# Splitting expert 0's first gather of h rows around the last chunk's store, with retuned PE warm-up matmuls

A Trainium2 kernel in raw Bass, reviewed for correctness before it was run.

## The reference

~~~python
import numpy as np
import jax
import jax.numpy as jnp
def _softmax(x, axis=-1):
    return jax.nn.softmax(x, axis=axis)
def _gelu(x):
    return jax.nn.gelu(x, approximate=True)
def _silu(x):
    return jax.nn.silu(x)
def _sigmoid(x):
    return jax.nn.sigmoid(x)
def _layernorm(x, axis=-1, eps=1e-05):
    m = jnp.mean(x, axis=axis, keepdims=True)
    v = jnp.var(x, axis=axis, keepdims=True)
    return (x - m) / jnp.sqrt(v + eps)
def _scatter_add(tgt, idx, src, axis=0):
    return tgt.at[idx].add(src)
def _segment_sum(src, seg, n):
    return jax.ops.segment_sum(src, seg, n)
kernel_name = 'mk_adaln_ffn_d1_seqx_r2_eb3615'
def setup_inputs(seed: int=0):
    np.random.seed(seed)
    _w = jnp.asarray
    def _rec_inputs():
        import jax
        import jax.numpy as jnp
        _rk = jax.random.key(seed)
        x = -0.0003929 + 0.9999 * jax.random.normal(jax.random.fold_in(_rk, 1), (4, 1024, 512), jnp.float32)
        _lenS = 1024 - jax.random.randint(jax.random.fold_in(_rk, 7), (4,), 0, max(1, 1024 // 4) + 1, jnp.int32)
        _lenS2 = 1024 - jax.random.randint(jax.random.fold_in(_rk, 8), (4,), 0, max(1, 1024 // 4) + 1, jnp.int32)
        itok_B_0_63 = jax.random.randint(jax.random.fold_in(_rk, 11), (4,), 0, 64, jnp.int32)
        return (x, itok_B_0_63)
    x, itok_B_0_63 = _rec_inputs()
    def _L0_cond_setup():
        import jax, jax.numpy as jnp
        import numpy as np
        NUM_CATEGORIES = 64
        INPUT_DIM = 512
        HIDDEN_DIM = 512
        B = 128
        S = 64
        key = jax.random.key(seed)
        kx, kc, kw = jax.random.split(key, 3)
        x = jax.random.normal(kx, (B, S, INPUT_DIM), dtype=jnp.float32)
        cat_ids = jax.random.randint(kc, (B,), 0, NUM_CATEGORIES, dtype=jnp.int32)
        W = 0.02 * jax.random.normal(kw, (NUM_CATEGORIES, INPUT_DIM, HIDDEN_DIM), dtype=jnp.float32)
        b = jnp.zeros((NUM_CATEGORIES, HIDDEN_DIM), dtype=jnp.float32)
        return {'x': x, 'cat_ids': cat_ids, 'W': W, 'b': b}
    _L0_cond_all = _L0_cond_setup()
    _L0_cond_in = {k: v for k, v in _L0_cond_all.items() if k in ('W', 'b')}
    del _L0_cond_all
    def _L0_ffn_setup():
        import math
        import jax, jax.numpy as jnp
        import numpy as np
        B, S, D, F, E = (8, 1024, 512, 2048, 8)
        CAPACITY_FACTOR = 1.0
        key = jax.random.key(seed)
        k1, k2, k3, k4 = jax.random.split(key, 4)
        x = jax.random.normal(k1, (B, S, D), dtype=jnp.float32)
        Wr = jax.random.normal(k2, (D, E), dtype=jnp.float32) * (1.0 / math.sqrt(D))
        W1 = jax.random.normal(k3, (E, D, F), dtype=jnp.float32) * (1.0 / math.sqrt(D))
        W2 = jax.random.normal(k4, (E, F, D), dtype=jnp.float32) * (1.0 / math.sqrt(F))
        return {'x': x, 'Wr': Wr, 'W1': W1, 'W2': W2}
    _L0_ffn_all = _L0_ffn_setup()
    _L0_ffn_in = {k: v for k, v in _L0_ffn_all.items() if k in ('Wr', 'W1', 'W2')}
    del _L0_ffn_all
    return {'x': x, 'itok_B_0_63': itok_B_0_63, 'L0_cond_W': _L0_cond_in['W'], 'L0_cond_b': _L0_cond_in['b'], 'L0_ffn_Wr': _L0_ffn_in['Wr'], 'L0_ffn_W1': _L0_ffn_in['W1'], 'L0_ffn_W2': _L0_ffn_in['W2']}
def reference(x, itok_B_0_63, L0_cond_W, L0_cond_b, L0_ffn_Wr, L0_ffn_W1, L0_ffn_W2):
    import jax
    import jax.numpy as jnp
    def _L0_cond_ref(x, cat_ids, W, b):
        import jax, jax.numpy as jnp
        import numpy as np
        NUM_CATEGORIES = 64
        INPUT_DIM = 512
        HIDDEN_DIM = 512
        B = 128
        S = 64
        selected_W = W[cat_ids]
        selected_b = b[cat_ids]
        out = jnp.einsum('bsd,bdh->bsh', x, selected_W) + selected_b[:, None, :]
        return out
    def _L0_ffn_ref(x, Wr, W1, W2):
        import math
        import jax, jax.numpy as jnp
        import numpy as np
        B, S, D, F, E = (8, 1024, 512, 2048, 8)
        CAPACITY_FACTOR = 1.0
        b, s, d = x.shape
        t = b * s
        cap = max(math.ceil(t * CAPACITY_FACTOR / E), 1)
        xf = x.reshape(t, d)
        probs = jax.nn.softmax(xf.astype(jnp.float32) @ Wr, axis=-1)
        eidx = jnp.argmax(probs, axis=-1)
        p_tok = jnp.take_along_axis(probs, eidx[:, None], axis=1)[:, 0]
        onehot = jax.nn.one_hot(eidx, E, dtype=jnp.int32)
        rank_all = jnp.cumsum(onehot, axis=0) - onehot
        rank = jnp.take_along_axis(rank_all, eidx[:, None], axis=1)[:, 0]
        keep = rank < cap
        slot = jnp.where(keep, rank, cap)
        dispatch = jnp.zeros((E, cap + 1), dtype=jnp.int32).at[eidx, slot].set(jnp.arange(t, dtype=jnp.int32))
        valid = jnp.zeros((E, cap + 1), dtype=bool).at[eidx, slot].set(keep)
        dispatch = dispatch[:, :cap]
        valid = valid[:, :cap]
        xe = xf[dispatch]
        h = jnp.maximum(jnp.einsum('ecd,edf->ecf', xe, W1), 0.0)
        ye = jnp.einsum('ecf,efd->ecd', h, W2)
        pe = p_tok[dispatch]
        ye = ye * (pe * valid.astype(ye.dtype))[:, :, None]
        y = jnp.zeros((t, d), dtype=x.dtype).at[dispatch.reshape(-1)].add(ye.reshape(E * cap, d).astype(x.dtype))
        return y.reshape(b, s, d)
    x = x + _L0_ffn_ref(_L0_cond_ref(x, itok_B_0_63, L0_cond_W, L0_cond_b), L0_ffn_Wr, L0_ffn_W1, L0_ffn_W2)
    return x
_drawn_inputs = setup_inputs
def setup_inputs(seed=0):
    import zlib
    import numpy as np
    out = dict(_drawn_inputs(seed))
    spreads = {'L0_cond_b': (0.0, 0.1)}
    factors = {}
    for name, (base, spread) in spreads.items():
        noise = np.random.default_rng([zlib.crc32(name.encode()), seed]).standard_normal(out[name].shape)
        drawn = base * np.exp(spread * noise) if base else spread * noise
        out[name] = jnp.asarray(drawn.astype(out[name].dtype))
    for name, factor in factors.items():
        out[name] = (out[name] * factor).astype(out[name].dtype)
    return out
~~~

## The kernel before

This version passed the check below.

Parts that the change does not touch are left out, as marked.

~~~python
import concourse.bass as bass
from concourse import mybir
from contextlib import ExitStack
def moe_kernel(nc, x, x_t, cat, cond_w, cond_wt, cond_b, cond_br, w_r, w_1, w_2, out, h_rows):
    f32, f32r = mybir.dt.float32, mybir.dt.float32r
    bf16, f16, u32 = mybir.dt.bfloat16, mybir.dt.float16, mybir.dt.uint32
    ALU = mybir.AluOpType
    ACTF = mybir.ActivationFunctionType
    AX = mybir.AxisListType
    P = 128
    TOKENS, D = x.shape
    E = w_r.shape[1]
    F = w_1.shape[2]
    CATS = cond_w.shape[0]
    BATCH = cat.shape[1]
    CAP = TOKENS // E
    DK = D // P
    CH = 512
    TPC = CH // P
    NCH = TOKENS // CH
    NT = TOKENS // P
    CPB = NCH // BATCH
    SB = CAP // P
    FT = F // P
    QF = CH // P
    QN = F // CH
    HB = 2 * QF
    HI, LO = 0, 1
    TPB = TPC * CPB
    G = 32
    M_TURN = [4, 9, 14, 19]
    M_SUM = [5, 10, 15, 20]
    ROUTE = [6, 7, 11, 12, 16, 17, 21, 22]
    CHOOSE = [8, 13, 18, 23]
    PLACE = [9, 14, 19, 25]
    FILL = [11, 16, 21, 27]
    SPLIT_X = [None, None] + [(TPC * (c - 1), TPC * (c - 1) + 1) for c in range(2, NCH)]
    SPLIT_W = [None] + [tuple(2 * TPC * b - n for n in (3, 3, 2, 1)) for b in range(1, BATCH)]
    KEEP_FIRST, KEEP_GATHER, KEEP_BLOCK = 14, 20, 2
    SPLIT_W1 = [NT - 8, NT - 5]
    TURN = {2 * QF - 1: (0, 1), 3 * QF - 1: (2, 3)}
    Q = 6
    SKIP = 2 * TOKENS
    G = 32
    NG = CAP // G
    NQ = P // G
    ctx = ExitStack()
    with ctx:
        def sb(name, shape, dt):
            return ctx.enter_context(nc.sbuf_tensor(name, shape, dt))
        def sem(name):
            return ctx.enter_context(nc.semaphore(name))
        stage = sb("stage", [P, 4, DK, CH], f32)
        with nc.sbuf_tensor("x_more", [P, 2, DK, CH], f32) as x_more:
            pass
        w1s = [sb(f"w1_split{n}", [P, 2, DK, CH], f32r) for n in (1, 0)][::-1]
        w2s = sb("w2_split", [P, 2, 2, DK, CH], f32r)
        xts = sb("xt_split", [P, 4, 2, DK, CH], f32r)
        x_in = [stage[:, 2, :, :], stage[:, 3, :, :], x_more[:, 0, :, :], x_more[:, 1, :, :]]
        hts = xts[:, 2:4, :, :, :].rearrange("p c a (h r) n -> p (c a h) r n", r=2)
        rows = sb("rows", [P, 2, TPC, D], f32)
        b_rows = sb("b_rows", [P, BATCH, D], f32)
        select = sb("select", [P, TPB, CAP], bf16)
        logits_t = sb("logits_t", [P, CPB, P], f32)
        m_rows = sb("m_rows", [P, P], f32)
        ident = sb("ident", [P, P], f32)
        iota_c = sb("iota_c", [P, CAP], f16)
        before = sb("before", [P, P], bf16)
        ones = sb("ones", [P, P], bf16)
        wr32 = sb("wr32", [P, DK, G], f32)
        m32 = sb("m32", [P, 2, DK, G], f32)
        b_col = sb("b_col", [P, BATCH, DK], f32)
        cat_sb = sb("cat_sb", [1, BATCH], mybir.dt.int32)
        bias_g = sb("bias_g", [P, 2], f32)
        zeros = sb("zeros", [P, CH], bf16)
        first_e = sb("first_e", [P, TPB, E], f32)
        top = sb("top", [P, TPB], f32)
        diff = sb("diff", [P, TPB, E], f32)
        score = sb("score", [P, TPB, E], f32)
        best = sb("best", [P, TPB], f32)
        onehot = sb("onehot", [P, TPB, E], bf16)
        count = sb("count", [P, 2, E], bf16)
        added = sb("added", [P, E], f32)
        expo = sb("expo", [P, TPB, E], f32)
        total = sb("total", [P, TPB], f32)
        prob = sb("prob", [P, TPB], f32)
        rest = sb("rest", [P, TPB], f32)
        payload = sb("payload", [P, NT, Q], bf16)
        packed = sb("packed", [P, TPB, E, Q], bf16)
        ranks = sb("ranks", [P, TPB, E], f32)
        place_all = sb("place_all", [P, NT], f32)
        drop_f = sb("drop_f", [P, NT], f32)
        drop_all = sb("drop_all", [P, NT], u32)
        table = sb("table", [P, SB, E, Q], f32)
        tok_f = sb("tok_f", [P, E, SB], f32)
        hole = sb("hole", [P, E, SB], f32)
        tok_all = sb("tok_all", [P, E, SB], u32)
        put_all = sb("put_all", [P, E, SB], u32)
        p_low = sb("p_low", [P, E, SB], f32)
        part = sb("part", [P, 1], f32)
        spread_w = sb("spread_w", [P, NQ, NQ, G], f32)
        idx_all = sb("idx_all", [P, E, NG], u32)
        p_all = sb("p_all", [P, E, SB], f32)
        p_cur = sb("p_cur", [P, SB], f32)
        y_ps = ctx.enter_context(nc.psum_tensor("y_ps", [P, SB, D], f32))
        acc_ps = ctx.enter_context(nc.psum_tensor("acc_ps", [P, 2, CH], f32))
        tp_ps = ctx.enter_context(nc.psum_tensor("tp_ps", [P, 2, CH], f32))
        cond_ps = [acc_ps[:, 0, :], acc_ps[:, 1, :], tp_ps[:, 1, :]]
        def cond_bank(n):
            return y_ps[:, 3, :] if n == TPC - 1 else cond_ps[n if n < TPC else (n - TPC) % 3]
        table_ps = y_ps[:, 0, 0:SB * E * Q].rearrange("p (s n) -> p s n", s=SB)
        turned_ps = y_ps[:, 1, 0:CPB * P].rearrange("p (c n) -> p c n", c=CPB)
        tok_ps = y_ps[:, 1, 0:CPB * P].rearrange("p (t g) -> p t g", t=TPB)[:, :, 0:E]
        rank_ps = y_ps[:, 2, 0:TPB * E]
        idx_ps = y_ps[:, 1, 0:NQ * E * SB].rearrange("p (q e s) -> p q e s", q=NQ, e=E)
        m_ps = y_ps[:, 3, 0:P]
        bias_ps = y_ps[:, 3, P:P + 1]
        turn_ps = tp_ps[:, 0, 0:P]
        s_cat = sem("cat_loaded")
        s_const = sem("small_loaded")
        s_wr0 = sem("wr_zeroed")
        s_brow = [sem(f"bias_rows{b}_loaded") for b in range(BATCH)]
        s_x0 = [sem(f"first_xt_block{k}") for k in range(DK)]
        s_w0 = [sem(f"first_cond_block{k}") for k in range(DK)]
        s_stage = [sem(f"stage{n}_full") for n in range(4)]
        s_xin = [s_stage[2], s_stage[3], sem("xt_in2_full"), sem("xt_in3_full")]
        s_mask = sem("masks_made")
# ... lines 128 to 166 left out
        s_y = sem("y_ps_read")
        s_hg = [sem(f"h_gathered{n}") for n in range(SB)]
        s_rows = sem("h_rows_here")
        s_xg = sem("x_gathered")
        s_put = sem("scattered")
        A_LOADS = [BATCH, BATCH - 1, 1, 2]
        w1_v = w_1.rearrange("e (k p) f -> p e k f", p=P)
        w2_v = w_2.rearrange("e (q k p) d -> p (e q) k d", p=P, k=DK)
        xt_v = x_t.rearrange("(k p) n -> p k n", p=P)
        h_parts = h_rows.rearrange("n (a d) -> (n a) d", a=NQ)
        h_quart = rows[:, 0, :, :].rearrange("p t d -> p (t d)")
        x_v = x.rearrange("(e t p) d -> p e t d", p=P, t=BATCH)
        h_v = h_rows.rearrange("(c t p) d -> p c t d", p=P, t=TPC)
        block = ctx.enter_context(nc.Block(no_gpsimd_drain=True))
        @block.sync
        def _(sp):
            def load_w1(e, q, slot):
                sp.dma_start(stage[:, slot, :, :],
                             w1_v[:, bass.ds(e, 1), :, q * CH:(q + 1) * CH].rearrange("p o k f -> p (o k) f")
                             ).then_inc(s_stage[slot], 16)
            def load_w2(n, slot):
                sp.dma_start(stage[:, 2 + slot, :, :],
                             w2_v[:, bass.ds(n, 1), :, :].rearrange("p o k d -> p (o k) d")
                             ).then_inc(s_stage[2 + slot], 16)
            sp.dma_start(cat_sb[0:1, :], cat).then_inc(s_cat, 16)
# ... lines 192 to 195 left out
            def cond_view(b):
                return cond_w[bass.ds(cats[b], 1), :, :].rearrange("o (k p) h -> p (o k) h", p=P)
            for k in range(DK):
                sp.dma_start(stage[:, 1, k, :], cond_view(0)[:, k, :]).then_inc(s_w0[k], 16)
            def load_cond_wt(b):
                sp.dma_start(stage[:, 0, :, :], cond_wt[bass.ds(cats[b], 1), :, :].rearrange(
                    "o (p k) d -> p (o k) d", p=P)).then_inc(s_stage[0], 16)
            def load_xt(c):
                sp.dma_start(x_in[c % 4], xt_v[:, :, c * CH:(c + 1) * CH]).then_inc(s_xin[c % 4], 16)
            def load_bias_rows(b):
                sp.dma_start(b_rows[:, b, :], cond_br[bass.ds(cats[b], 1), :].to_broadcast([P, D])
                             ).then_inc(s_brow[b], 16)
            load_xt(1)
# ... lines 209 to 213 left out
            for b in range(BATCH):
                sp.dma_start(b_col[:, b, :], cond_b[bass.ds(cats[b], 1), :].rearrange("o (p k) -> p (o k)", p=P)
                             ).then_inc(s_const, 16)
            def load_next_xt(c):
# ... lines 218 to 229 left out
                load_next_xt(CPB * b + 1)
                sp.wait_ge(s_turn, b)
                load_cond_wt(b)
                sp.wait_ge(s_wlo, DK * b)
                sp.dma_start(stage[:, 1, :, :], cond_view(b)).then_inc(s_stage[1], 16)
                load_bias_rows(b)
            sp.wait_ge(s_xlo, DK + 2 * (NCH - 4))
            sp.wait_ge(s_lt, NCH - 3)
            load_w2(0, 0)
            sp.wait_ge(s_turn, BATCH)
            load_w1(0, 0, 0)
            sp.wait_ge(s_wlo, DK * BATCH)
            load_w1(0, 1, 1)
            sp.wait_ge(s_xlo, DK + 2 * (NCH - 3))
            sp.wait_ge(s_lt, NCH - 2)
            load_w2(1, 1)
            for t in range(TPC):
                sp.wait_ge(s_accf, TPC * (NCH - 1) + t + 1)
                sp.dma_start(h_v[:, NCH - 1, t, :], rows[:, (NCH - 1) % 2, t, :]).then_inc(s_hlast, 16)
            def load_x_rows(e):
                sp.dma_start(b_rows[:, :, :], x_v[:, bass.ds(e, 1), :, :].rearrange("p o t d -> p (o t) d")
                             ).then_inc(s_xrow, 16)
            def load_later(e, q):
                later = q + 2
                sp.wait_ge(s_w1lo, e * (2 * QN) + 2 * (q + 1))
                load_w1(e + later // QN, later % QN, q % 2)
                sp.wait_ge(s_w2lo, e * (2 * QN) + 2 * (q + 1))
                load_w2(e * QN + later, q % 2)
            for s in range(SB):
                sp.wait_ge(s_hg[s], 16)
            with sp.Fori(0, E - 1) as e:
                for q in range(QN):
                    load_later(e, q)
                    if q == 1:
                        sp.wait_ge(s_xfree, e + 1)
                        load_x_rows(e)
            for q in range(QN - 2):
                load_later(E - 1, q)
            sp.wait_ge(s_xfree, E)
            load_x_rows(E - 1)
            sp.wait_ge(s_w1lo, 2 * (E * QN - 1))
            sp.sem_inc(s_stage[0], 16)
        @block.gpsimd
        def _(pool):
            nc.gpsimd.memset(ones[:, :], 1.0).then_inc(s_mask, 1)
            nc.gpsimd.memset(zeros[:, :], 0.0).then_inc(s_mask, 1)
            nc.gpsimd.memset(wr32[:, :, :], 0.0).then_inc(s_wr0, 1)
            nc.gpsimd.memset(m32[:, :, :, :], 0.0).then_inc(s_wr0, 1)
            nc.gpsimd.memset(ident[:, :], 0.0).then_inc(s_mask, 1)
            nc.gpsimd.memset(before[:, :], 1.0).then_inc(s_mask, 1)
            nc.gpsimd.memset(payload[:, :, :], 1.0).then_inc(s_mask, 1)
            nc.gpsimd.memset(count[:, 0, :], 0.0).then_inc(s_mask, 1)
            pool.wait_ge(s_mask, 6)
            nc.gpsimd.affine_select(out=ident[:, :], in_=ident[:, :], compare_op=ALU.not_equal, fill=1.0,
                                    base=0, pattern=[[-1, P]], channel_multiplier=1).then_inc(s_mask, 1)
            nc.gpsimd.affine_select(out=before[:, :], in_=before[:, :], compare_op=ALU.is_gt, fill=0.0,
                                    base=0, pattern=[[1, P]], channel_multiplier=-1).then_inc(s_mask, 1)
            nc.gpsimd.iota(iota_c[:, :], pattern=[[1, CAP]], base=0, channel_multiplier=0,
                           allow_small_or_imprecise_dtypes=True).then_inc(s_mask, 1)
            nc.gpsimd.iota(first_e[:, :, :], pattern=[[0, TPB], [-1, E]], base=E, channel_multiplier=0,
                           allow_small_or_imprecise_dtypes=True).then_inc(s_mask, 1)
            nc.gpsimd.iota(payload[:, :, 0], pattern=[[1, NT]], base=0, channel_multiplier=0,
                           allow_small_or_imprecise_dtypes=True).then_inc(s_mask, 1)
            nc.gpsimd.iota(payload[:, :, 1], pattern=[[0, NT]], base=0, channel_multiplier=1,
                           allow_small_or_imprecise_dtypes=True).then_inc(s_mask, 1)
            pool.wait_ge(s_mask, 12)
            nc.gpsimd.tensor_copy(spread_w[:, :, :, :], ident[:, :].rearrange("p (q g) -> p q g", q=NQ)
                                  .unsqueeze(2).to_broadcast([P, NQ, NQ, G])).then_inc(s_mask, 1)
            for c in range(NCH - 1):
                pool.wait_ge(s_accf, TPC * (c + 1))
                pool.dma_start(h_v[:, c, :, :], rows[:, c % 2, :, :]).then_inc(s_hst[c % 2], 16)
            def gather(which, source, e, done):
                for s in range(SB):
                    pool.indirect_dma_start(
                        out=rows[:, which, s, :], out_offset=None, in_=source,
                        in_offset=bass.IndirectOffsetOnAxis(ap=tok_all[:, e, s:s + 1], axis=0),
                        bounds_check=TOKENS - 1, oob_is_err=False).then_inc(done[s], 16)
            def gather_quarters(e):
                for t in range(NG):
                    pool.indirect_dma_start(
                        out=h_quart[:, t * P:(t + 1) * P], out_offset=None, in_=h_parts,
                        in_offset=bass.IndirectOffsetOnAxis(ap=idx_all[:, e, t:t + 1], axis=0),
                        bounds_check=NQ * TOKENS - 1, oob_is_err=False).then_inc(s_hq, 16)
            pool.wait_ge(s_idx, 1)
            pool.wait_ge(s_hst[0], 16 * (NCH // 2))
            pool.wait_ge(s_hst[1], 16 * (NCH // 2 - 1))
            pool.wait_ge(s_hlast, 16 * TPC)
            pool.sem_inc(s_xfree, 1)
            gather(0, h_rows, 0, s_hg)
            pool.wait_ge(s_tp, DK)
            pool.wait_ge(s_quart, 1)
            gather_quarters(1)
            gather(1, x, 0, [s_xg] * SB)
            for e in range(E):
                pool.wait_ge(s_hq, 16 * NG * min(e + 1, E - 1))
                pool.sem_inc(s_rows, 1)
                if e + 2 < E:
                    pool.wait_ge(s_tp, DK * (e + 2))
                    gather_quarters(e + 2)
                pool.wait_ge(s_xrow, 16 * (e + 1))
                for t in range(BATCH):
                    pool.indirect_dma_start(
                        out=out, out_offset=bass.IndirectOffsetOnAxis(ap=drop_all[:, BATCH * e + t:BATCH * e + t + 1],
                                                                      axis=0),
                        in_=b_rows[:, t, :], in_offset=None,
                        bounds_check=TOKENS - 1, oob_is_err=False).then_inc(s_drop, 16)
                for s in range(SB):
                    pool.wait_ge(s_y, SB * e + s + 2)
                    pool.indirect_dma_start(
                        out=out, out_offset=bass.IndirectOffsetOnAxis(ap=put_all[:, e, s:s + 1], axis=0),
                        in_=rows[:, 1, s, :], in_offset=None,
                        bounds_check=TOKENS - 1, oob_is_err=False).then_inc(s_put, 16)
                pool.wait_ge(s_put, 16 * SB * (e + 1))
                pool.wait_ge(s_drop, 16 * BATCH * (e + 1))
                pool.sem_inc(s_xfree, 1)
                if e + 1 < E:
                    gather(1, x, e + 1, [s_xg] * SB)
        @block.scalar
        def _(act):
# ... lines 349 to 358 left out
            def split_cond(b, k):
                if b == 0:
                    act.wait_ge(s_w0[k], 16)
                else:
                    act.wait_ge(s_stage[1], 16 * b)
                if b >= 2:
# ... lines 365 to 390 left out
            for k in range(DK):
                act.dma_start(stage[:, 2, k, :], xt_v[:, k, 0:CH]).then_inc(s_x0[k], 16)
            for k, w in ((0, None), (1, 0), (2, 1), (3, 2), (None, 3)):
                if k is not None:
                    split_first(k)
                if w is not None:
                    split_cond(0, w)
            for h in range(2):
                split_xt(1, h)
            for n in range(NT):
                if n in M_TURN:
                    copy_turned(M_TURN.index(n))
                if n in ROUTE:
                    copy_logits(ROUTE.index(n))
                if n in CHOOSE:
                    exps(CHOOSE.index(n))
                for c in range(2, NCH):
                    for h in range(2):
# ... lines 409 to 414 left out
                if n in SPLIT_W1:
                    split_w1(SPLIT_W1.index(n), 16 * (A_LOADS[0] + 1), 0)
            def split_xe(n, par, k, bank):
                act.wait_ge(s_tp, n + 1)
# ... lines 419 to 421 left out
            with act.Fori(0, E // 2) as pair:
                for par in range(2):
                    for j in range(FT):
# ... lines 425 to 429 left out
                        if m < 2:
                            slot = (q + 1) % 2
                            split_w1(m, pair * (16 * QN) + 16 * ((par * QN + q + 1) // 2 + 1 + A_LOADS[slot]), slot)
                        else:
                            slot = q % 2
                            split_w2(m - 2, pair * (16 * QN) + 16 * ((par * QN + q) // 2 + 1 + A_LOADS[2 + slot]), slot)
# ... lines 436 to 439 left out
        def _(dve):
            chained = [0]
            def then(ins):
                chained[0] += 1
                ins.then_inc(s_dve, 1)
# ... lines 445 to 464 left out
            def store_h(c, t):
# ... lines 466 to 469 left out
                if n % (TPC * CPB) == 0:
                    dve.wait_ge(s_brow[c // CPB], 16)
                nc.vector.tensor_tensor(rows[:, c % 2, t, :], cond_bank(n), b_rows[:, c // CPB, :],
                                        ALU.add).then_inc(s_accf, 1)
            def wide(v):
                return v.unsqueeze(2).to_broadcast([P, TPB, E])
            def choose(b):
                dve.wait_ge(s_lg, b + 1)
                then(nc.vector.tensor_reduce(top[:, :], tok_ps, AX.X, ALU.max))
                if b >= 1:
                    dve.wait_ge(s_exp, b)
# ... lines 481 to 484 left out
                dve.wait_ge(s_diff, b + 1)
                then(nc.vector.scalar_tensor_tensor(score[:, :, :], diff[:, :, :], 0.0, first_e[:, :, :],
                                                    ALU.is_equal, ALU.mult))
                then(nc.vector.tensor_reduce(best[:, :], score[:, :, :], AX.X, ALU.max))
                if b >= 1:
                    dve.wait_ge(s_rank, b)
                then(nc.vector.tensor_tensor(onehot[:, :, :], score[:, :, :], wide(best[:, :]), ALU.is_equal))
                then(nc.vector.tensor_reduce(added[:, :], onehot[:, :, :].rearrange("p t e -> p e t"),
                                             AX.X, ALU.add))
                nc.vector.tensor_tensor(count[:, 1 - b % 2, :], count[:, b % 2, :], added[:, :], ALU.add
                                        ).then_inc(s_oh, 1)
            def place(b):
                tiles = slice(TPB * b, TPB * (b + 1))
                dve.wait_ge(s_exp, b + 1)
                then(nc.vector.tensor_reduce(total[:, :], expo[:, :, :], AX.X, ALU.add))
                then(nc.vector.reciprocal(prob[:, :], total[:, :]))
                then(nc.vector.tensor_copy(payload[:, tiles, 3], prob[:, :]))
                then(nc.vector.tensor_tensor(rest[:, :], prob[:, :], payload[:, tiles, 3], ALU.subtract))
                then(nc.vector.tensor_copy(payload[:, tiles, 4], rest[:, :]))
                then(nc.vector.tensor_tensor(payload[:, tiles, 5], rest[:, :], payload[:, tiles, 4], ALU.subtract))
                if b >= 1:
                    dve.wait_ge(s_tab, b)
                nc.vector.tensor_tensor(packed[:, :, :, :],
                                        onehot[:, :, :].unsqueeze(3).to_broadcast([P, TPB, E, Q]),
                                        payload[:, tiles, :].unsqueeze(2).to_broadcast([P, TPB, E, Q]),
                                        ALU.mult)
                dve.wait_ge(s_rank, b + 1)
                then(nc.vector.tensor_tensor(ranks[:, :, :], rank_ps.rearrange("p (t e) -> p t e", t=TPB),
                                             onehot[:, :, :], ALU.mult))
                then(nc.vector.tensor_reduce(place_all[:, tiles], ranks[:, :, :], AX.X, ALU.add))
                for t in range(TPB):
                    last = nc.vector.tensor_scalar(select[:, t, :], iota_c[:, :], place_all[:, TPB * b + t:TPB * b + t + 1], None,
                                                   ALU.is_equal)
                last.then_inc(s_sel, 1)
            def split_w1(half, count, slot):
                dve.wait_ge(s_w1hi, count)
                ks = slice(2 * half, 2 * half + 2)
                nc.vector.tensor_tensor(w1s[slot][:, LO, ks, :], stage[:, slot, ks, :],
                                        w1s[slot][:, HI, ks, :].bitcast(f32), ALU.subtract).then_inc(s_w1lo, 1)
            def split_w2(half, count, slot):
                dve.wait_ge(s_w2hi, count)
                ks = slice(2 * half, 2 * half + 2)
                nc.vector.tensor_tensor(w2s[:, slot, LO, ks, :], stage[:, 2 + slot, ks, :],
                                        w2s[:, slot, HI, ks, :].bitcast(f32), ALU.subtract).then_inc(s_w2lo, 1)
            def make_tables():
                by_e = "p s e -> p e s"
                dve.wait_ge(s_tab, BATCH)
                then(nc.vector.tensor_copy(table[:, :, :, :].rearrange("p s e q -> p s (e q)"),
                                           table_ps))
                then(nc.vector.scalar_tensor_tensor(tok_f[:, :, :], table[:, :, :, 0].rearrange(by_e), float(P),
                                                    table[:, :, :, 1].rearrange(by_e), ALU.mult, ALU.add))
                then(nc.vector.tensor_copy(tok_all[:, :, :], tok_f[:, :, :]))
                then(nc.vector.scalar_tensor_tensor(drop_f[:, :], payload[:, :, 0], float(P), payload[:, :, 1],
                                                    ALU.mult, ALU.add))
                then(nc.vector.tensor_scalar(place_all[:, :], place_all[:, :], float(CAP), float(SKIP),
                                             ALU.is_lt, ALU.mult))
                then(nc.vector.tensor_tensor(drop_f[:, :], drop_f[:, :], place_all[:, :], ALU.add))
                then(nc.vector.tensor_copy(drop_all[:, :], drop_f[:, :]))
                then(nc.vector.tensor_scalar(hole[:, :, :], table[:, :, :, 2].rearrange(by_e), -float(SKIP),
                                             float(SKIP), ALU.mult, ALU.add))
                then(nc.vector.tensor_tensor(put_all[:, :, :], tok_f[:, :, :], hole[:, :, :], ALU.add))
                then(nc.vector.tensor_tensor(p_low[:, :, :], table[:, :, :, 4].rearrange(by_e),
                                             table[:, :, :, 5].rearrange(by_e), ALU.add))
                nc.vector.tensor_tensor(p_all[:, :, :], table[:, :, :, 3].rearrange(by_e), p_low[:, :, :],
                                        ALU.add).then_inc(s_idx, 1)
            for a in range(NQ):
                last = nc.vector.memset(part[a * G:(a + 1) * G, :], float(a))
            then(last)
            dve.wait_ge(s_mask, 13)
            for k, w in ((0, None), (1, 0), (2, 1), (3, 2), (None, 3)):
                if k is not None:
                    split_first(k)
                if w is not None:
                    split_cond(0, w)
            for h in range(2):
                split_xt(1, h)
            for n in range(NT):
                store_h(n // TPC, n % TPC)
                if n in M_SUM:
                    copy_m(M_SUM.index(n))
                if n in CHOOSE:
                    choose(CHOOSE.index(n))
                if n in PLACE:
                    place(PLACE.index(n))
                for c in range(2, NCH):
                    for h in range(2):
# ... lines 571 to 576 left out
                if n in SPLIT_W1:
                    split_w1(SPLIT_W1.index(n), SPLIT_W1.index(n) + 1, 0)
                if n == FILL[-1] + 1:
                    make_tables()
# ... lines 581 to 584 left out
            dve.wait_ge(s_spread, 1)
            nc.vector.tensor_scalar(idx_all[:, :, :].rearrange("p e (s q) -> p q e s", q=NQ), idx_ps, float(NQ),
                                    part[:, 0:1], ALU.mult, ALU.add).then_inc(s_quart, 1)
            for k in range(DK):
                split_xe(k, 0, k, y_ps[:, k, :])
# ... lines 590 to 595 left out
            with dve.Fori(0, E // 2) as pair:
                for par in range(2):
                    e = pair * 2 + par
                    for j in range(FT):
# ... lines 600 to 606 left out
                        if m < 2:
                            split_w1(m, halves + m + 3, (q + 1) % 2)
                        else:
                            split_w2(m - 2, halves + m - 1, q % 2)
                        if j in TURN:
# ... lines 612 to 617 left out
                    dve.wait_ge(s_y, e * SB + 1)
                    nc.vector.tensor_copy(p_cur[:, :], p_all[:, bass.ds(e, 1), :].rearrange("p o s -> p (o s)")
                                          ).then_inc(s_pcur, 1)
                    dve.wait_ge(s_pcur, e + 1)
                    dve.wait_ge(s_xg, e * 64 + 64)
                    for s in range(SB):
                        dve.wait_ge(s_f2, e * SB + s + 1)
                        nc.vector.scalar_tensor_tensor(rows[:, 1, s, :], y_ps[:, s, :], p_cur[:, s:s + 1],
                                                       rows[:, 1, s, :], ALU.mult, ALU.add).then_inc(s_y, 1)
        @block.tensor
        def _(pe):
            PARTS = ((HI, HI), (HI, LO), (LO, HI))
            def m_turn(b):
                pe.wait_ge(s_stage[0], 16 * (b + 1))
                if b == 0:
                    pe.wait_ge(s_const, 16 * (BATCH + 1))
                    pe.wait_ge(s_wr0, 2)
                    pe.wait_ge(s_accf, TPC)
                else:
                    pe.wait_ge(s_ltc, CPB * b)
                    pe.wait_ge(s_mcopy, b)
# ... lines 639 to 669 left out
            def rank_of(b):
# ... lines 671 to 673 left out
                nc.tensor.matmul(rank_ps, before[:, :], onehot[:, :, :].rearrange("p t e -> p (t e)"),
                                 start=True, stop=False)
                for t in range(TPB - 1):
                    later = TPB - 1 - t
                    nc.tensor.matmul(rank_ps[:, (t + 1) * E:], ones[:, :],
                                     onehot[:, t:t + 1, :].to_broadcast([P, later, E]),
                                     start=False, stop=False)
                nc.tensor.matmul(rank_ps, ones[:, :],
                                 count[:, b % 2, :].unsqueeze(1).to_broadcast([P, TPB, E]),
                                 start=False, stop=True).then_inc(s_rank, 1)
            def fill_table(b):
                pe.wait_ge(s_sel, b + 1)
                for t in range(TPB):
                    for s in range(SB):
                        last = nc.tensor.matmul(table_ps[:, s, :], select[:, t, s * P:(s + 1) * P],
                                                packed[:, t, :, :].rearrange("p e q -> p (e q)"),
                                                start=False, stop=(b, t, s) == (BATCH - 1, TPB - 1, SB - 1))
                last.then_inc(s_tab, 1)
            def open_table():
                nc.tensor.matmul(table_ps.rearrange("p s n -> p (s n)"), ones[:, :], zeros[:, 0:SB * E * Q],
                                 start=True, stop=False)
            def first_tiles():
                for k in range(DK):
                    for a, w in PARTS:
# ... lines 698 to 700 left out
                        elif w == LO:
                            pe.wait_ge(s_wlo, k + 1)
                        else:
                            pe.wait_ge(s_xlo, k + 1)
                        if k == DK - 1:
                            continue
                        for t in range(TPC):
                            nc.tensor.matmul(cond_bank(t), xts[:, 0, a, k, t * P:(t + 1) * P], w2s[:, 0, w, k, :],
                                             start=(k == 0 and (a, w) == (HI, HI)), stop=False)
                for t in range(TPC):
                    for a, w in PARTS:
                        last = nc.tensor.matmul(cond_bank(t), xts[:, 0, a, DK - 1, t * P:(t + 1) * P],
                                                w2s[:, 0, w, DK - 1, :], start=False, stop=(a, w) == (LO, HI))
                    last.then_inc(s_acc, 1)
            def cond_tile(c, t):
                n = TPC * c + t
                if t == 0:
                    pe.wait_ge(s_xlo, DK + 2 * c)
                    pe.wait_ge(s_wlo, DK * (c // CPB + 1))
                pe.wait_ge(s_accf, n - 3 if n < TPC + 3 else n - 2)
                for k in range(DK):
                    for a, w in PARTS:
# ... lines 723 to 726 left out
                last.then_inc(s_acc, 1)
            def keep_warm(times):
                for _ in range(times):
                    nc.tensor.matmul(acc_ps[:, 1, :], ones[:, :], zeros[:, :], start=True, stop=True)
            pe.wait_ge(s_mask, 2)
            keep_warm(KEEP_FIRST)
            first_tiles()
            pe.wait_ge(s_mask, 13)
            open_table()
            for n in range(TPC, NT):
                cond_tile(n // TPC, n % TPC)
                if n in FILL:
                    fill_table(FILL.index(n))
                if n in M_TURN:
                    m_turn(M_TURN.index(n))
                if n in M_SUM:
                    m_sum(M_SUM.index(n))
                if n in ROUTE:
                    route(ROUTE.index(n))
                if n in CHOOSE:
                    by_token(CHOOSE.index(n))
                if n in PLACE:
                    rank_of(PLACE.index(n))
            def transpose_block(bank, s, k):
                return nc.tensor.transpose(bank[:, s * P:(s + 1) * P], rows[:, 0, s, :].rearrange(
                    "p (r b) -> p b r", b=DK)[:, k, :], ident[:, :])
            def spread(q):
                return nc.tensor.matmul(idx_ps[:, q, :, :].rearrange("p e s -> p (e s)"),
                                        spread_w[:, q, :, :].rearrange("p a g -> p (a g)"),
                                        tok_f[:, :, :].rearrange("p e s -> p (e s)"), start=True, stop=True)
            pe.wait_ge(s_idx, 1)
            for q in range(NQ):
                last = spread(q)
            last.then_inc(s_spread, 1)
            pe.wait_ge(s_accf, NT)
            keep_warm(KEEP_GATHER)
            pe.wait_ge(s_quart, 1)
            for s in range(SB):
                pe.wait_ge(s_hg[s], 16)
                for k in range(DK):
                    last = transpose_block(y_ps[:, k, :], s, k)
                    if s == SB - 1:
                        last.then_inc(s_tp, 1)
                if s < SB - 1:
                    keep_warm(KEEP_BLOCK)
            with pe.Fori(0, E // 2) as pair:
                for par in range(2):
                    def second(q):
                        pe.wait_ge(s_w2lo, pair * (4 * QN) + 2 * (par * QN + q + 1))
                        if q == 0:
                            pe.wait_ge(s_y, pair * (2 * SB) + par * SB + 1)
                        pe.wait_ge(s_accf, NT + pair * (2 * FT) + par * FT + QF * (q + 1))
                        for s in range(SB):
                            for jj in range(QF):
                                j = q * QF + jj
                                for a, w in PARTS:
                                    last = nc.tensor.matmul(y_ps[:, s, :], hts[:, j % HB, a, s * P:(s + 1) * P],
                                                            w2s[:, q % 2, w, jj, :],
                                                            start=(j == 0 and (a, w) == (HI, HI)),
                                                            stop=(j == FT - 1 and (a, w) == (LO, HI)))
                            if q == QN - 1:
                                last.then_inc(s_f2, 1)
                    for j in range(FT):
                        slot, jj = (j // QF) % 2, j % QF
                        tile = pair * (2 * FT) + par * FT + j
                        if jj == 0:
                            pe.wait_ge(s_w1lo, pair * (4 * QN) + 2 * (par * QN + j // QF + 1))
                        pe.wait_ge(s_accf, NT - 1 + tile)
                        for k in range(DK):
                            if j == 0:
                                pe.wait_ge(s_xelo, pair * (2 * DK) + par * DK + k + 1)
                            for w, a in PARTS:
                                last = nc.tensor.matmul(acc_ps[:, j % 2, :], w1s[slot][:, w, k, jj * P:(jj + 1) * P],
                                                        xts[:, par, a, k, :],
# ... lines 801 to 806 left out
def kernel(**inputs):
# ... lines 808 to 827 left out
    }
    nc = bacc.Bacc("TRN2", target_bir_lowering=False, num_devices=1)
    args = [nc.dram_tensor(n, a.shape, mybir.dt.from_np(a.dtype), kind="ExternalInput").ap()
            for n, a in arrays.items()]
    out = nc.dram_tensor("out", x.shape, mybir.dt.float32, kind="ExternalOutput").ap()
    h_rows = nc.dram_tensor("h_rows", x.shape, mybir.dt.float32).ap()
    moe_kernel(nc, *args, out, h_rows)
    r = run_bass_kernel_spmd(nc, [arrays], core_ids=[0])
    return r.results[0]["out"].reshape(batch, seq, width)
~~~

## The change

The first gather of h rows for expert 0 used to wait until the last chunk of h had been stored. It now runs in two passes over the same destination. The first starts once the index tables are ready and chunks 0 to 6 are in DRAM, and fetches only tokens below `TOKENS - CH`. The second runs after the last chunk lands, using an index table `tok_late` that pushes the tokens already fetched out of bounds. The counts of dummy matmuls that keep TensorE busy are adjusted to the new timeline, with a few added after the last transpose block.

~~~diff
--- before.py
+++ after.py
@@ -35,9 +35,9 @@
     PLACE = [9, 14, 19, 25]
     FILL = [11, 16, 21, 27]
     SPLIT_X = [None, None] + [(TPC * (c - 1), TPC * (c - 1) + 1) for c in range(2, NCH)]
     SPLIT_W = [None] + [tuple(2 * TPC * b - n for n in (3, 3, 2, 1)) for b in range(1, BATCH)]
-    KEEP_FIRST, KEEP_GATHER, KEEP_BLOCK = 14, 20, 2
+    KEEP_FIRST, KEEP_GATHER, KEEP_BLOCK, KEEP_SPLIT = 14, 25, 3, 5
     SPLIT_W1 = [NT - 8, NT - 5]
     TURN = {2 * QF - 1: (0, 1), 3 * QF - 1: (2, 3)}
     Q = 6
     SKIP = 2 * TOKENS
@@ -94,8 +94,10 @@
         table = sb("table", [P, SB, E, Q], f32)
         tok_f = sb("tok_f", [P, E, SB], f32)
         hole = sb("hole", [P, E, SB], f32)
         tok_all = sb("tok_all", [P, E, SB], u32)
+        tok_late = sb("tok_late", [P, SB], u32)
+        late_f = sb("late_f", [P, SB], f32)
         put_all = sb("put_all", [P, E, SB], u32)
         p_low = sb("p_low", [P, E, SB], f32)
         part = sb("part", [P, 1], f32)
         spread_w = sb("spread_w", [P, NQ, NQ, G], f32)
@@ -255,9 +257,9 @@
                 load_w1(e + later // QN, later % QN, q % 2)
                 sp.wait_ge(s_w2lo, e * (2 * QN) + 2 * (q + 1))
                 load_w2(e * QN + later, q % 2)
             for s in range(SB):
-                sp.wait_ge(s_hg[s], 16)
+                sp.wait_ge(s_hg[s], 32)
             with sp.Fori(0, E - 1) as e:
                 for q in range(QN):
                     load_later(e, q)
                     if q == 1:
@@ -312,11 +314,18 @@
                         bounds_check=NQ * TOKENS - 1, oob_is_err=False).then_inc(s_hq, 16)
             pool.wait_ge(s_idx, 1)
             pool.wait_ge(s_hst[0], 16 * (NCH // 2))
             pool.wait_ge(s_hst[1], 16 * (NCH // 2 - 1))
+            def gather_first(index, tokens):
+                for s in range(SB):
+                    pool.indirect_dma_start(
+                        out=rows[:, 0, s, :], out_offset=None, in_=h_rows,
+                        in_offset=bass.IndirectOffsetOnAxis(ap=index[:, s:s + 1], axis=0),
+                        bounds_check=tokens - 1, oob_is_err=False).then_inc(s_hg[s], 16)
+            gather_first(tok_all[:, 0, :], TOKENS - CH)
             pool.wait_ge(s_hlast, 16 * TPC)
+            gather_first(tok_late, TOKENS)
             pool.sem_inc(s_xfree, 1)
-            gather(0, h_rows, 0, s_hg)
             pool.wait_ge(s_tp, DK)
             pool.wait_ge(s_quart, 1)
             gather_quarters(1)
             gather(1, x, 0, [s_xg] * SB)
@@ -533,8 +542,11 @@
                                            table_ps))
                 then(nc.vector.scalar_tensor_tensor(tok_f[:, :, :], table[:, :, :, 0].rearrange(by_e), float(P),
                                                     table[:, :, :, 1].rearrange(by_e), ALU.mult, ALU.add))
                 then(nc.vector.tensor_copy(tok_all[:, :, :], tok_f[:, :, :]))
+                then(nc.vector.tensor_scalar(late_f[:, :], tok_f[:, 0, :], float(TOKENS - CH), float(SKIP),
+                                             ALU.is_lt, ALU.mult))
+                then(nc.vector.tensor_tensor(tok_late[:, :], tok_f[:, 0, :], late_f[:, :], ALU.add))
                 then(nc.vector.scalar_tensor_tensor(drop_f[:, :], payload[:, :, 0], float(P), payload[:, :, 1],
                                                     ALU.mult, ALU.add))
                 then(nc.vector.tensor_scalar(place_all[:, :], place_all[:, :], float(CAP), float(SKIP),
                                              ALU.is_lt, ALU.mult))
@@ -761,15 +773,14 @@
             pe.wait_ge(s_accf, NT)
             keep_warm(KEEP_GATHER)
             pe.wait_ge(s_quart, 1)
             for s in range(SB):
-                pe.wait_ge(s_hg[s], 16)
+                pe.wait_ge(s_hg[s], 32)
                 for k in range(DK):
                     last = transpose_block(y_ps[:, k, :], s, k)
                     if s == SB - 1:
                         last.then_inc(s_tp, 1)
-                if s < SB - 1:
-                    keep_warm(KEEP_BLOCK)
+                keep_warm(KEEP_BLOCK if s < SB - 1 else KEEP_SPLIT)
             with pe.Fori(0, E // 2) as pair:
                 for par in range(2):
                     def second(q):
                         pe.wait_ge(s_w2lo, pair * (4 * QN) + 2 * (par * QN + q + 1))
~~~

## The check

The check is the build for the chip, then a run in the instruction-level simulator with its race detector on. The run must end, and the outputs must be finite and agree with the reference within bounds. The ways it can end:

A. it passes
B. a data race: two accesses to the same memory (SBUF, PSUM or DRAM) that nothing orders, a PSUM bank conflict among them
C. a semaphore race: a wait that different increments can meet, or an increment or clear that is not ordered with a wait and can change what the wait sees
D. deadlock or hang: instructions wait on each other for ever, whether the build finds the cycle, the simulator stops, or the run times out
E. NaN or inf turns up in an output or on the way
F. wrong values: finite, but they differ from the reference by more than the check allows
G. a read of memory that was never written or still holds another tile's data, or an access out of bounds
H. the build refuses the kernel: no space, an operand or instruction that the hardware rules do not allow, or a check of the builder such as low-precision accumulation
I. the chip stops the program with an error

## The review, before the run

The numbers are TOKENS 4096, CH 512, NCH 8, SB 4, CAP 512 and SKIP 8192.

**h_rows in DRAM.** The early gather runs while SP may still be storing chunk 7.
- `s_hst[0]` at 64 covers chunks 0, 2, 4 and 6. `s_hst[1]` at 48 covers chunks 1, 3 and 5. Rows 0 to 3583 have therefore landed.
- `h_v` maps row = 512c + 128t + p, and the token number is 128·tile + p. Chunk 7 is exactly rows 3584 to 4095.
- The early bound is `tokens - 1` = 3583, so no row of chunk 7 is fetched. The late pass follows `pool.wait_ge(s_hlast, 16 * TPC)`.
- The bytes are disjoint. A detector that charged the gather with all of `h_rows` would still see an unordered read against SP's write.

**rows[:, 0, s, :], the least trusted place.** Both passes name the same destination, and no wait on `s_hg` stands between them.
- A slot with token < 3584 is written only by the early pass; its late index is at least 8192 and is skipped. A slot with token ≥ 3584 is skipped early and written late. Each partition row has exactly one writer.
- Safety depends on skipped rows counting as not written.
- The passing version already issues `drop_all` and `put_all` scatters into `out` with no wait on `s_drop` between them, disjoint only through the same skipping. That is evidence that it is accepted, but there the skipped side is the indirect DRAM side. Here it is the direct SBUF side.

**Earlier users of rows[:, 0].** Chunk 6 was its last content and its store is covered by the 64 count. Chunk 7 uses `rows[:, 1]`. `gather_quarters(1)` reuses `rows[:, 0]` only after `s_tp` reaches DK, which follows PE's waits on both passes.

**Semaphores.** Each `s_hg[s]` receives 16 + 16. The visible waiters on SP and PE both ask for 32, so neither pass alone can satisfy them. Nothing increments these semaphores later. `s_xfree` is still raised once before the expert loop, after `s_hlast`.

**Deadlock.** The late pass needs SP's last stores. Those need `s_accf` from DVE, which consumes PE's cond tiles. PE waits on `s_hg` only after all cond tiles, and SP waits on it only after the stores. There is no cycle.

**Index arithmetic.** `late_f` is 8192 or 0, and `tok_late` is at most 11775, exact in fp32. The u32 output from fp32 inputs matches `put_all`. Both new operations go through `then`, ahead of the increment of `s_idx`, so Pool reads finished tables. Empty slots hold token 0. They are fetched early, skipped late, and still dropped by `put_all`.

**Uninitialised data.** Slots skipped early hold chunk 6's finite rows until the late pass fills them. PE reads only after 32.

**PSUM.** The extra `keep_warm(KEEP_SPLIT)` writes `acc_ps[:, 1, :]` after `pe.wait_ge(s_accf, NT)`, so DVE has read every cond tile there. The transposes and their readers use `y_ps`, which is in other banks. The first FFN matmul into bank 1 follows in PE order with a fresh start. The counts 25, 3 and 5 change no result.

**Build.** The two new tensors add 32 bytes per partition to roughly 205 KiB, under the roughly 208 KiB the Trainium skill's SBUF page gives as usable. Slices `index[:, s:s + 1]` are `[P, 1]` for both the AP and the tensor handle. `gather` is still used for x.

**Numerics.** The same rows reach the same slots, so results should not change.

The remaining doubt is whether the detector charges a partly skipped gather with its whole source or destination. The existing scatters and the real disjointness make passing likelier.

Chances: A 0.60, B 0.32, C 0.02, D 0.01, E 0.01, F 0.02, G 0.01, H 0.01, I 0.00.

Forecast: A.

## The result

The version failed with a data race.

~~~text
RaceCondition: Single-core race (core 0)
WRITE(rows) without proper synchronization with prior op WRITE(rows) that updates h_gathered0 to 16, but this WRITE only waited on h_gathered0 >= 0. Both are SDMA packets (numbered per (queue, engine) ring, over the whole run, in the order their producers registered them): prior is packets on SWDGE queue 0 (qPoolDynamic) engines 0,1,2,3,4,5,6,7,8,9,10,11,12,13,14,15 (#7 on engine 0); current is packets on SWDGE queue 0 (qPoolDynamic) engines 0,1,2,3,4,5,6,7,8,9,10,11,12,13,14,15 (#11 on engine 0): same ring (engine 0), but no packet from #7 up to (not including) #11 carries DMB or WB, and a bi [cut]
Prior Instruction I-335 :  PL DMACopy out=[dt.float32@rows_set:[[4096, 128], [1, 512]]] in=[dt.float32@h_rows_set:[[512, 4096], [1, 512]], dt.uint32@tok_all_set:[[32, 128], [1, 1]], R[Pool_val_3583_333]] queue=qPoolDynamic mode=Copy oob_is_err=False cce_op=AluOpType.bypass single_packet=False ant_dge_precooked=False  update:S[h_gathered0]+=16
Current Instruction I-348 :  PL DMACopy out=[dt.float32@rows_set:[[4096, 128], [1, 512]]] in=[dt.float32@h_rows_set:[[512, 4096], [1, 512]], dt.uint32@tok_late_set:[[4, 128], [1, 1]], R[Pool_val_4095_346]] queue=qPoolDynamic mode=Copy oob_is_err=False cce_op=AluOpType.bypass single_packet=False ant_dge_precooked=False  update:S[h_gathered0]+=16
~~~

## The repair

A later version passed the same check. Against the failing version:

~~~diff
--- before.py
+++ after.py
@@ -312,23 +312,25 @@
                         out=h_quart[:, t * P:(t + 1) * P], out_offset=None, in_=h_parts,
                         in_offset=bass.IndirectOffsetOnAxis(ap=idx_all[:, e, t:t + 1], axis=0),
                         bounds_check=NQ * TOKENS - 1, oob_is_err=False).then_inc(s_hq, 16)
             pool.wait_ge(s_idx, 1)
             pool.wait_ge(s_hst[0], 16 * (NCH // 2))
             pool.wait_ge(s_hst[1], 16 * (NCH // 2 - 1))
             def gather_first(index, tokens):
                 for s in range(SB):
                     pool.indirect_dma_start(
-                        out=rows[:, 0, s, :], out_offset=None, in_=h_rows,
+                        out=rows[:, 0, s, :], out_offset=None, in_=h_rows[0:tokens, :],
                         in_offset=bass.IndirectOffsetOnAxis(ap=index[:, s:s + 1], axis=0),
                         bounds_check=tokens - 1, oob_is_err=False).then_inc(s_hg[s], 16)
             gather_first(tok_all[:, 0, :], TOKENS - CH)
             pool.wait_ge(s_hlast, 16 * TPC)
+            for s in range(SB):
+                pool.wait_ge(s_hg[s], 16)
             gather_first(tok_late, TOKENS)
             pool.sem_inc(s_xfree, 1)
             pool.wait_ge(s_tp, DK)
             pool.wait_ge(s_quart, 1)
             gather_quarters(1)
             gather(1, x, 0, [s_xg] * SB)
             for e in range(E):
                 pool.wait_ge(s_hq, 16 * NG * min(e + 1, E - 1))
                 pool.sem_inc(s_rows, 1)
~~~

## Which parts matter

Each of these was run through the same check:

- only the part of the repair at lines 321 to 321 (from `out=rows[:, 0, s, :], out_offset=None, in_=h_rows,`) of the failing version: failed with a data race, as before
- only the part of the repair at lines 326 to 326 (from `gather_first(tok_late, TOKENS)`) of the failing version: passed the check

## Why

**The fault.** `gather_first` is called twice, and both calls write `out=rows[:, 0, s, :]` for s = 0 to 3. Between the calls Pool executes only `pool.wait_ge(s_hlast, 16 * TPC)`. That wait covers SP's stores of chunk 7 and says nothing about the early gathers. No line waits on `s_hg` before the second call.

**How the message comes about.** The prior instruction carries `tok_all` and `Pool_val_3583`, so it belongs to the early call, whose bound is 4096 − 512 − 1 = 3583. The current one carries `tok_late` and `Pool_val_4095`, so it belongs to the late call. Both update `h_gathered0`, so both are the s = 0 trip.

The early gather takes that semaphore to 16 when it completes. At the late gather's issue, Pool has waited for nothing on it, hence "only waited on h_gathered0 >= 0".

The packet numbers fit one packet per DMA on engine 0. Seven chunk stores (`NCH - 1`) are #0 to #6, four early gathers are #7 to #10, and the first late gather is #11. The message adds that being on the same ring does not help, since no packet from #7 up to #11 carries DMB or WB. The Trainium skill's page "DMA: Bandwidth & Descriptors" agrees that sharing a queue and engine does not order two DMAs' writes; the completion semaphore does.

**Why disjoint indices did not count.** By the arithmetic, each partition of a slot is fetched by one pass only. Tokens below 3584 are in bounds early and moved to 8192 or more late. Tokens from 3584 up are out of bounds early and in bounds late.

That split lives in the index values. The message prints both destinations as the same plain pattern, `[[4096, 128], [1, 512]]`: 128 partitions by 512 elements. The two writes therefore overlap completely as declared.

**The repair.** The runs of parts decide.
- The inserted loop `pool.wait_ge(s_hg[s], 16)` before `gather_first(tok_late, TOKENS)` passed on its own. At that point only the early pass can have incremented `s_hg`, so 16 means that pass has landed. This is real ordering, so it cures the race rather than silencing the check. It puts the two passes in order; it would not save the early rows if a skipped late row were to touch its destination.
- The slice `in_=h_rows[0:tokens, :]` failed on its own with a data race, as before. It neither changes the destination nor adds a wait. For the late call it is the whole tensor. For the early call it narrows the declared source to rows 0 to 3583, which leaves out chunk 7.

The wait for 32 on SP and PE, the `tok_late` arithmetic and the `KEEP_*` counts stand unchanged in the version that passed.

**Not settled.** The evidence does not show why the early gather, declared over all 4096 rows of `h_rows`, raised no race against SP's store of chunk 7 in the waits-only run. Nor does it show why the unordered scatters into `out` are accepted. The message itself is cut off.

## On a chip

Probably only the checker objects: by the index arithmetic in the code each partition row has one effective writer, and PE reads only after `s_hg[s]` reaches 32. This holds only if an entry skipped by the bounds check leaves its SBUF destination untouched, which nothing shown states for a gather. No run on a chip is shown.

## The review in hindsight

The review found the exact place. It named `rows[:, 0, s, :]` the least trusted and wrote that "no wait on `s_hg` stands between them". It gave B a chance of 0.32, but forecast A.

The step that went wrong was the analogy with the `drop_all` and `put_all` scatters: "That is evidence that it is accepted". There the shared tensor `out` is the indirect side. The review saw that "Here it is the direct SBUF side" and did not follow that difference through. It judged it likelier than not that the detector would credit skipping driven by run-time index values.

The code shows the difference before any run. `out=rows[:, 0, s, :], out_offset=None` is an ordinary access pattern over 128 partitions and the full width, identical in both calls. Only the index table (`tok_all` or `tok_late`) and the bound `tokens - 1` tell the calls apart. With two identical declared writes and no wait on the first one's semaphore, B was the better forecast. The closing line "the real disjointness make passing likelier" weighed the values above the declared operands.

The other B suspicion, a gather charged with all of `h_rows`, did not come true: the version with only the waits added keeps the full source and passed.

The findings on index arithmetic, semaphore totals, absence of a cycle and PSUM use are borne out as far as the check goes, since those lines stayed in the version that passed.

## What to carry to other kernels

When one DMA is split into several passes over the same destination, look for a wait on the earlier pass's completion semaphore before the later pass is issued; sharing a queue and engine does not order their writes. Disjointness that exists only in index values and bounds skipping did not satisfy the race check when the destination was a plain access pattern. That a pattern was accepted on the indirect side of a DMA did not carry over to the direct side here. A final wait on the combined total tells the reader that both passes have landed, but does not order the two writers.
